# A change to a kernel

A Trainium2 kernel in raw Bass. Each change is traced through the code before it is run; then its result is given, and at the end why.

## The inputs

From the reference program:

~~~python
kernel_name = 'mk_xattn_ffn_d1_seqx_r4_336b1c'
~~~

The reference program's inputs, by name, type and shape:

~~~text
x: float32 [8, 256, 256]
ctx_1024: float32 [8, 256, 256]
L0_xattn_W_q: float32 [256, 256]
L0_xattn_W_k: float32 [256, 256]
L0_xattn_W_v: float32 [256, 256]
L0_xattn_b_v: float32 [256]
L0_xattn_W_o: float32 [256, 256]
L0_xattn_b_o: float32 [256]
L0_ffn_wg: float32 [256, 8]
L0_ffn_w1: float32 [8, 256, 1024]
L0_ffn_b1: float32 [8, 1024]
L0_ffn_w2: float32 [8, 1024, 256]
L0_ffn_b2: float32 [8, 256]
~~~

## The kernel

This version passes the check below. Parts that the changes do not touch are left out, as marked.

~~~python
# ... lines 1 to 3 stand in the diff
P = 128
F32 = mybir.dt.float32
F32R = mybir.dt.float32r
BF16 = mybir.dt.bfloat16
I32 = mybir.dt.int32
U32 = mybir.dt.uint32
ALU = mybir.AluOpType
ACT = mybir.ActivationFunctionType
AX_X = mybir.AxisListType.X
HEADS = 16
HD = 16
# ... lines 15 to 20 stand in the diff
WEIGHT_PARTS = (0, 4, 8, 9, 10)
# ... lines 22 to 27 stand in the diff
    eng.wait_ge(started, 1)
    eng.wait_ge(semaphore, value)
def attention(nc, sem, sb, persist, x, ctx_in, Wq, Wk, Wv, bv, Wo, bo, wg, w1, b1, w2, b2, xn_rows, out):
    B, S, D = x.shape
    x_all, ident, dl_all, expert_all, ps = (persist[k] for k in ("x_all", "ident", "dl_all", "expert_all", "ps"))
# ... lines 33 to 38 left out
    prob_score = ps[:, 3:6, :].rearrange("p a b -> p (a b)")
    value_bank = ps[:, 7, :]
    bank = [ps[:, 2, :], ps[:, 6, :]]
# ... lines 42 to 47 left out
    identb = sb("identb", [P, P], BF16)
    mask0 = sb("mask0", [P, HPG, P], BF16)
# ... lines 50 to 59 left out
    ve2 = sb("ve2", [P, 2, 2], F32)
    rs2 = sb("rs2", [P, 2, 2], F32)
    xT_hi = sb("xT_hi", [P, 2, S], F32R)
# ... lines 63 to 78 stand in the diff
    attn = sb("attn", [P, 2, HEADS, HD], F32)
    aT_hi = sb("aT_hi", [P, 2, S], F32R)
    aT_lo = sb("aT_lo", [P, 2, S], F32R)
    x2n = sb("x2n", [P, 2, D], F32)
    x2T = sb("x2T", [P, 2, S], F32)
# ... lines 84 to 90 left out
    const_tmp, const_ready, ones_ready, v_padded = sem("const_tmp"), sem("const_ready"), sem("ones_ready"), sem("v_padded")
    w_hi_ready, w_lo_ready = sem("w_hi_ready"), sem("w_lo_ready")
    ln1_stats, ln1_pow, xn_ready, xbo_ready = sem("ln1_stats"), sem("ln1_pow"), sem("xn_ready"), sem("xbo_ready")
    tx_done, tc_done = sem("tx_done"), sem("tc_done")
# ... lines 95 to 105 stand in the diff
    at_done, aT_hi_ready, aT_lo_ready, op_done = sem("at_done"), sem("aT_hi_ready"), sem("aT_lo_ready"), sem("op_done")
    x2_ready, ln2_stats, ln2_pow, x2n_ready, x2n_stored = (sem(n) for n in ("x2_ready", "ln2_stats", "ln2_pow", "x2n_ready", "x2n_stored"))
    x2t_done, x2T_ready, rt_done, lg_ready, top_ready, top_used = (sem(n) for n in ("x2t_done", "x2T_ready", "rt_done", "lg_ready", "top_ready", "top_used"))
# ... lines 109 to 113 left out
    def steps(eng, step):
# ... lines 115 to 117 left out
        for s in range(1, B - 3):
            step(s, s % 2)
        step(B - 3, (B - 3) % 2)
        step(B - 2, (B - 2) % 2, proj_part=False)
        step(B - 1, (B - 1) % 2, proj_part=False, max_part=False)
        step(B, B % 2, proj_part=False, max_part=False, score_part=False)
    def max_unit(u):
        g, part = divmod(u, 3)
        return (1, HPG * g + 2 * part, 2) if part < 2 else (0, HPG * g, HPG)
    def is_head(max_part, score_part):
        return max_part and not score_part
    def is_late(proj_part, score_part):
        return score_part and not proj_part
    def first(s, n):
        return isinstance(s, int) and s < n
    def weight_views(n, dst):
        if n >= 2:
            return [(dst[:, n].rearrange("p a b -> p (a b)"), w_raw[:, n].rearrange("p a b -> p (a b)"))]
        out = []
        for k in range(2):
            src = w_raw[:, n, k, :].rearrange("p (h f d) -> p f d h", f=2, d=HD)
            to = dst[:, n, k, :].rearrange("p (f d h) -> p f d h", f=2, d=HD)
            out += [(to[:, f], src[:, f]) for f in range(2)]
        return out
    block = nc.Block()
    with block:
        @block.sync
        def _(sp):
            sp.dma_start(x_all[:, 0:2, :], x_tiles[:, 0:2, :]).then_inc(x0_loaded, 16)
            sp.dma_start(c_sb[:, :, :], ctx_tiles[0]).then_inc(ctx_loaded, 16)
            sp.dma_start(w_raw[:, 0], Wq.rearrange("(k p) n -> p k n", p=P)).then_inc(wqkvo_loaded[0], 16)
            sp.dma_start(w_raw[:, 1], Wk.rearrange("(k p) n -> p k n", p=P)).then_inc(wqkvo_loaded[1], 16)
# ... lines 150 to 190 stand in the diff
        @block.gpsimd
        def _(pool):
            pool.dma_start(bv_bc[:, :], bv.rearrange("(a n) -> a n", a=1).broadcast_to([P, D])).then_inc(small_loaded, 16)
            pool.dma_start(bo_bc[:, :], bo.rearrange("(a n) -> a n", a=1).broadcast_to([P, D])).then_inc(small_loaded, 16)
            pool.dma_start(wg_sb[:, :, :], wg.rearrange("(k p) e -> p k e", p=P)).then_inc(small_loaded, 16)
            pool.memset(ident[:, :], 1.0).then_inc(const_tmp, 1)
# ... lines 197 to 206 stand in the diff
                pool.memset(mask1[:, :, :], 0.0).then_inc(const_tmp, 1)
                pool.wait_ge(const_tmp, 4)
                pool.affine_select(identb[:, :], identb[:, :], [[-1, P]], ALU.is_equal, 0.0, base=0, channel_multiplier=1).then_inc(const_ready, 1)
                pool.affine_select(mask1[:, :, :], mask1[:, :, :], [[0, 2], [-1, P]], ALU.is_gt, MASKED, base=0, channel_multiplier=1).then_inc(const_ready, 1)
                pool.affine_select(mask0[:, :, :], mask0[:, :, :], [[0, HPG], [-1, P]], ALU.is_gt, MASKED, base=0, channel_multiplier=1).then_inc(const_tmp, 1)
# ... lines 212 to 226 left out
            def powers(n, stats, mv, ve, rs, done):
                wait_alone(pool, started, stats, 4 * n + 4)
                pool.tensor_scalar(ve[:, 0, :], mv[:, :, 1], EPS, None, ALU.add).then_inc(done, 1)
                pool.tensor_scalar(ve[:, 1, :], mv[:, :, 0], -1.0, None, ALU.mult).then_inc(done, 1)
                wait_alone(pool, started, done, 4 * n + 2)
                pool.tensor_tensor(rs[:, 0, :], ve[:, 0, :], half[:, :], ALU.pow).then_inc(done, 1)
                wait_alone(pool, started, done, 4 * n + 3)
                pool.tensor_tensor(rs[:, 1, :], ve[:, 1, :], rs[:, 0, :], ALU.mult).then_inc(done, 1)
            def norm_powers(n):
                powers(n, ln1_stats, mv1, ve1, rs1, ln1_pow)
            def add_bias(n):
                pool.wait_ge(xn_ready, 2 * (n + 1))
                if first(n, 1):
# ... lines 240 to 242 left out
            def step(s, q, proj_part=True, max_part=True, score_part=True, out_part=True):
                def mask(g):
                    wait_alone(pool, started, exp_done, GROUPS * s + g + 1)
                    p0 = PT[g % 2][:, 0:HPG * S].rearrange("p (h i) -> p h i", h=HPG)
                    p1 = PT[g % 2][:, HPG * S:].rearrange("p (h i) -> p h i", h=HPG)
# ... lines 248 to 258 stand in the diff
                    mask(0)
                if is_late(proj_part, score_part):
                    mask(1)
                if out_part:
# ... lines 263 to 273 stand in the diff
                    mask(3)
            steps(pool, step)
            pool.wait_ge(const_tmp, 15)
        @block.scalar
        def _(act):
# ... lines 279 to 286 left out
            def round_weights(n):
                act.wait_ge(wqkvo_loaded[n], 16)
                for dst, src in weight_views(n, w_hi):
                    act.activation(dst, src, ACT.Copy).then_inc(w_hi_ready, 1)
            def round_bank(dst, src):
                return act.activation(dst[:, :, :].rearrange("p a b -> p (a b)"), src, ACT.Copy)
            def normalise(dst, n, mean_scale, done):
                for t in range(2):
                    x_tile = x_all[:, bass.ds(2 * n + t, 1), :].rearrange("p a m -> p (a m)")
                    act.activation(dst[:, t, :], x_tile, ACT.Identity, bias=mean_scale[:, 1, t:t + 1],
                                   scale=mean_scale[:, 0, t:t + 1]).then_inc(done, 1)
# ... lines 298 to 302 left out
            def step(s, q, proj_part=True, max_part=True, score_part=True, out_part=True):
                def exp(g):
                    act.wait_ge(b_done, GROUPS * s + g + 1)
                    if g >= 2:
                        act.wait_ge(av_done, GROUPS * s + g - 1)
                    elif not first(s, 1):
                        act.wait_ge(av_done, GROUPS * (s - 1) + g + 3)
                    act.activation(PT[g % 2][:, :], prob_score, ACT.Exp, scale=float(HD) ** -0.5).then_inc(exp_done, 1)
                def values(n):
                    act.wait_ge(av_done, GROUPS * s + 2 * n + 2)
                    if not first(s, 1):
                        act.wait_ge(ott_done, 2 * s)
                    act.activation(OT[:, 2 * n:2 * n + 2, :].rearrange("p a b -> p (a b)"), value_bank, ACT.Copy).then_inc(ot_ready, 1)
                def round_attention():
                    act.wait_ge(at_done, s)
                    round_bank(aT_hi, bank[1]).then_inc(aT_hi_ready, 1)
                def round_x():
                    act.wait_ge(tx_done, s + 3)
                    if not first(s, -1):
                        act.wait_ge(q_done, s + 2)
                    round_bank(xT_hi, bank[0]).then_inc(xT_hi_ready, 1)
                def round_context():
                    act.wait_ge(tc_done, s + 3)
                    if not first(s, -1):
                        act.wait_ge(v_done, s + 2)
                    round_bank(cT_hi, bank[0]).then_inc(cT_hi_ready, 1)
# ... lines 329 to 341 stand in the diff
                    normalise(x2n, s - 1, rs2, x2n_ready)
                def copy_x2():
                    act.wait_ge(x2t_done, s)
                    round_bank(x2T, bank[1]).then_inc(x2T_ready, 1)
                def copy_maxima():
                    act.wait_ge(nmT_done, s + 2)
# ... lines 348 to 353 stand in the diff
                    copy_maxima()
                    norm_x(s + 3)
                    round_queries()
                    round_keys()
                elif is_late(proj_part, score_part):
# ... lines 359 to 416 left out
        def _(dve):
# ... lines 418 to 425 left out
            def split_weights(n):
                for m, ((lo, src), (hi, _)) in enumerate(zip(weight_views(n, w_lo), weight_views(n, w_hi))):
                    dve.wait_ge(w_hi_ready, WEIGHT_PARTS[n] + m + 1)
                    dve.tensor_tensor(lo, src, hi.bitcast(F32), ALU.subtract).then_inc(w_lo_ready, 1)
            def split_lo(lo, hi, src, hi_ready, n, done):
# ... lines 431 to 436 stand in the diff
                    dve.max(top8[:, t, :], lg[:, t, :]).then_inc(top_ready, 1)
                wait_alone(dve, started, top_ready, 4 * n + 2)
                for t in range(2):
                    dve.max_index(idx8[:, t, :], top8[:, t, :], lg[:, t, :]).then_inc(top_ready, 1)
                dve.tensor_tensor(dl_all[:, bass.ds(2 * n, 2)], top8[:, :, 1], top8[:, :, 0], ALU.subtract).then_inc(top_used, 1)
# ... lines 442 to 444 left out
            def step(s, q, proj_part=True, max_part=True, score_part=True, out_part=True):
                def maxima(pair):
                    for u in (2 * pair, 2 * pair + 1):
                        dve.wait_ge(a_done, UNITS * (s + 1) + u + 1)
                        if u == 0 and not first(s, 0):
                            dve.wait_ge(nm_ready, 2 * (s + 1))
                        tile, h, count = max_unit(u)
                        dve.tensor_reduce(nm[:, tile, h:h + count], max_bank[u % 2].rearrange("p (h j) -> p h j", h=count),
                                          AX_X, ALU.max, negate=True).then_inc(max_done, 1)
                def normalise(t):
                    dve.wait_ge(ott_done, 2 * (s - 1) + t + 1)
                    heads = bank[1 - t].rearrange("p (h c) -> p h c", c=VW)
                    dve.reciprocal(rec[:, t, :], heads[:, :, HD]).then_inc(rec_ready, 1)
                    dve.wait_ge(rec_ready, 2 * (s - 1) + t + 1)
                    dve.tensor_tensor(attn[:, t], heads[:, :, 0:HD], rec[:, t, :].unsqueeze(2).broadcast_to([P, HEADS, HD]),
                                      ALU.mult).then_inc(norm_done, 1)
# ... lines 461 to 473 stand in the diff
                                      bv_bc[:, :].rearrange("p (h d) -> p h d", h=HEADS).unsqueeze(1).broadcast_to([P, 2, HEADS, HD]),
                                      ALU.add).then_inc(v_ready, 1)
                def add_output():
# ... lines 477 to 479 left out
                    dve.tensor_tensor(x2, bank[1].rearrange("p (t m) -> p t m", t=2), x2, ALU.add).then_inc(x2_ready, 1)
                    wait_alone(dve, started, x2_ready, s)
                    norm_stats(x2, st2, mv2, ln2_stats, s - 1)
                def next_stats():
                    if first(s, -1):
# ... lines 485 to 487 left out
                def logits():
                    dve.wait_ge(rt_done, s)
                    dve.tensor_copy(lg[:, :, :], bank[0][:, 0:2 * EXPERTS].rearrange("p (t e) -> p t e", t=2)).then_inc(lg_ready, 1)
                    top_two(s - 1)
                def split_maxima():
                    dve.wait_ge(max_done, UNITS * (s + 2))
                    if not first(s, 0):
# ... lines 495 to 509 stand in the diff
                    add_value_bias()
                    split_x()
# ... lines 512 to 517 left out
                    split_queries()
                    split_keys()
                elif is_late(proj_part, score_part):
# ... lines 521 to 541 left out
                else:
# ... lines 543 to 564 left out
                    if proj_part:
                        split_keys()
                    if first(s, -1):
# ... lines 568 to 578 left out
            steps(dve, step)
            dve.wait_ge(top_used, 3 * B)
        @block.tensor
# ... lines 582 to 592 stand in the diff
                            pe.wait_ge(max_done, UNITS * (s + 1) + u - 1)
                        tile, h0, count = max_unit(u)
                        width = (tile + 1) * P
                        for h in range(count):
                            pe.matmul(max_bank[u % 2][:, h * width:(h + 1) * width], Q[0:ROWS, h0 + h, tile * P:(tile + 1) * P],
                                      K[0:ROWS, h0 + h, 0:width], start=(h == 0), stop=False, skip_group_check=True)
                        diag = max_bank[u % 2].rearrange("p (h j) -> p h j", h=count)[:, :, tile * P:]
                        pe.matmul(diag, identb[:, :], mask1[:, :, :] if tile else mask0[:, :, :],
                                  start=False, stop=True, skip_group_check=True).then_inc(a_done, 1)
                def b_scores(g):
                    if g == 0:
                        pe.wait_ge(max_stacked, 16 * (s + 1))
                    if not (first(s, 1) and g == 0):
# ... lines 606 to 615 stand in the diff
                    pe.wait_ge(mask_done, 2 * (GROUPS * s + g + 1))
                    if g == 0:
                        pe.wait_ge(v_ready, s + 1)
                        if not first(s, 1):
# ... lines 620 to 622 left out
                    for hh in range(HPG):
                        h = HPG * g + hh
                        out = value_bank[VW * hh:VW * hh + VW, (g % 2) * S:(g % 2) * S + S]
                        pe.matmul(out, V[q][:, 0, h, :], PT[g % 2][:, hh * S:(hh + 1) * S], start=True, stop=False)
                        last = pe.matmul(out[:, P:S], V[q][:, 1, h, :], PT[g % 2][:, HPG * S + hh * P:HPG * S + (hh + 1) * P],
                                         start=False, stop=True)
                    last.then_inc(av_done, 1)
                def turn_values(t):
                    if t == 0:
                        pe.wait_ge(ot_ready, 2 * s)
                        if not (isinstance(s, int) and s > B - 1):
                            pe.wait_ge(nmT_ready, s + 1)
# ... lines 635 to 638 left out
                    for g in range(GROUPS):
                        last = pe.transpose(bank[1 - t][:, g * P:(g + 1) * P], OT[:, g, t * P:(t + 1) * P], ident[:, :])
                    last.then_inc(ott_done, 1)
                def turn(to, tile, done):
                    for k in range(2):
                        for t in range(2):
                            last = pe.transpose(to[:, k * S + t * P:k * S + (t + 1) * P], tile(t)[:, k * P:(k + 1) * P], ident[:, :])
                    last.then_inc(done, 1)
                def turn_x():
# ... lines 648 to 654 left out
                    turn(bank[0], lambda t: xn[:, t, :], tx_done)
                def turn_context():
                    pe.wait_ge(ctx_loaded, 16 * (s + 3))
                    pe.wait_ge(xT_lo_ready, s + 3)
                    turn(bank[0], lambda t: c_sb[:, t, :], tc_done)
                def turn_attention():
                    pe.wait_ge(norm_done, 2 * s)
                    turn(bank[1], lambda t: attn[:, t].rearrange("p h d -> p (h d)"), at_done)
# ... lines 663 to 681 stand in the diff
                        m = 0
                        for k in range(2):
                            for w, a in ((w_hi, hi), (w_lo, hi), (w_hi, lo)):
                                m += 1
                                last = pe.matmul(to[:, f * S:(f + 1) * S], w[:, n, k, f * P:(f + 1) * P], a[:, k, :],
                                                 start=(m == 1), stop=(m == 6))
                    last.then_inc(done, 1)
                def project(to, n, hi, lo, done):
                    for t in range(2):
                        m = 0
                        for k in range(2):
                            for a, w in ((hi, w_hi), (lo, w_hi), (hi, w_lo)):
                                m += 1
                                last = pe.matmul(to[:, t * D:(t + 1) * D], a[:, k, t * P:(t + 1) * P], w[:, n, k, :],
                                                 start=(m == 1), stop=(m == 6))
                    last.then_inc(done, 1)
                def queries():
                    pe.wait_ge(xT_lo_ready, s + 3)
                    if first(s, -1):
                        pe.wait_ge(w_lo_ready, WEIGHT_PARTS[1])
                    elif out_part:
                        pe.wait_ge(x2_ready, s)
# ... lines 704 to 710 stand in the diff
                    if first(s, -1):
                        pe.wait_ge(w_lo_ready, WEIGHT_PARTS[2])
# ... lines 713 to 719 stand in the diff
                    pe.wait_ge(aT_lo_ready, s)
                    project(bank[1], 3, aT_hi, aT_lo, op_done)
                def router():
                    pe.wait_ge(x2T_ready, s)
# ... lines 724 to 730 stand in the diff
                        for k in range(2):
                            last = pe.matmul(bank[0][:, t * EXPERTS:(t + 1) * EXPERTS], x2T[:, k, t * P:(t + 1) * P],
                                             wg_sb[:, k, :], start=(k == 0), stop=(k == 1))
                    last.then_inc(rt_done, 1)
                if is_head(max_part, score_part):
# ... lines 736 to 744 left out
                elif is_late(proj_part, score_part):
# ... lines 746 to 839 left out
def experts(nc, sem, sb, persist, out, w1, b1, w2, b2, xn_rows):
    E, D, H = w1.shape
    T = xn_rows.shape[0]
    TILES = T // P
    KT = TOPK * TILES
    CAP = TOPK * T // E
    ST = CAP // P
    SLOTS = E * ST
    C = H // P
    ident, dl_all, expert_all, ps = (persist[k] for k in ("ident", "dl_all", "expert_all", "ps"))
# ... lines 850 to 862 left out
    row = sb("row", [P, SLOTS], F32)
# ... lines 864 to 869 left out
    part = sb("part", [P, 3, KT], BF16)
    rest = sb("rest", [P, 2, KT], F32)
# ... lines 872 to 894 left out
    xt_done, xt_hi_ready, xt_lo_ready = sem("xt_done"), sem("xt_hi_ready"), sem("xt_lo_ready")
# ... lines 896 to 911 left out
    def static(e, n):
        return isinstance(e, int) and e >= n
    block = nc.Block()
    with block:
        @block.sync
        def _(sp):
            def step(e, q, it):
                if static(e, E - 2):
# ... lines 920 to 925 stand in the diff
                sp.dma_start(b1_sb[q][:, :], b1[e + 2].rearrange("(p c) -> p c", p=P)).then_inc(biases_loaded[q], 16)
                wait_alone(sp, started, biased, 2 * (e + 1))
                sp.dma_start(b2_bc[q][:, :], b2[bass.ds(e + 2, 1), :].broadcast_to([P, D])).then_inc(biases_loaded[q], 16)
            steps(step)(sp)
            for q in range(2):
                sp.wait_ge(scattered[q], 16 * ST * (E // 2))
        @block.gpsimd
        def _(pool):
            def gather(e, q):
                wait_alone(pool, started, gidx_ready, e + 1)
                if not (isinstance(e, int) and e < 2):
                    wait_alone(pool, started, xt_done, e - 1)
# ... lines 938 to 955 left out
            for n in range(3):
                pool.tensor_tensor(in_gate[:, :, n, :], eq[:, :, :], part[:, n, :].unsqueeze(2).broadcast_to([P, KT, SLOTS]), ALU.mult).then_inc(in_gate_ready, 1)
            steps(step)(pool)
        @block.scalar
        def _(act):
# ... lines 961 to 969 left out
            def turn_rows(e, q):
                act.wait_ge(xt_done, e + 1)
# ... lines 972 to 994 left out
        def _(dve):
# ... lines 996 to 1035 left out
            def weights_part(e, q, n):
                dve.wait_ge(wh_ready, 4 * e + n + 1)
                if n < 2:
                    dve.tensor_tensor(w1_lo[q][:, n].rearrange("p c j -> p j c"), raw1[q][:, n, :].rearrange("p (j c) -> p j c", c=C),
                                      w1_hi[q][:, n].rearrange("p c j -> p j c").bitcast(F32), ALU.subtract).then_inc(wl_ready, 1)
                else:
                    k = n - 2
                    dve.tensor_tensor(w2_lo[q][:, 4 * k:4 * k + 4], raw2[q][:, 4 * k:4 * k + 4],
                                      w2_hi[q][:, 4 * k:4 * k + 4].bitcast(F32), ALU.subtract).then_inc(wl_ready, 1)
            def turn_rows(e, q):
                for k in range(2):
                    dve.wait_ge(xt_hi_ready, 2 * e + k + 1)
                    dve.tensor_tensor(XT_lo[q][:, k, :], xt_bank[:, k, :], XT_hi[q][:, k, :].bitcast(F32), ALU.subtract).then_inc(xt_lo_ready, 1)
            def step(e, q, it):
                if not static(e, E - 2):
                    dve.wait_ge(xt_done, e + 1)
                    dve.tensor_copy(gather_idx[q][:, :], from_row[:, bass.ds(ST * (e + 2), ST)]).then_inc(gidx_ready, 1)
                for c in range(C):
# ... lines 1054 to 1058 left out
                    dve.tensor_tensor(h_lo[c % 4][:, :], hr[c % 2][:, :], h_hi[c % 4][:, :].bitcast(F32), ALU.subtract).then_inc(hl_ready, 1)
# ... lines 1060 to 1083 left out
            for n in range(3):
                dve.tensor_copy(part[:, n, :], left).then_inc(gate_parts, 1)
                if n < 2:
                    dve.wait_ge(gate_parts, 2 * n + 1)
                    dve.tensor_tensor(rest[:, n, :], left, part[:, n, :], ALU.subtract).then_inc(gate_parts, 1)
# ... lines 1089 to 1093 left out
        def _(pe):
# ... lines 1095 to 1099 left out
            for n in range(KT):
                if n % 8 == 0:
                    pe.wait_ge(placed_b, n // 8 + 2)
                last = pe.matmul(ps[:, 1, 0:2 * SLOTS], in_slot[:, n, :], in_tile[:, n].rearrange("p a g -> p (a g)"),
                                 start=(n == 0), stop=(n == KT - 1))
            last.then_inc(table_done, 1)
            def turn_rows(e, q, it):
# ... lines 1107 to 1110 left out
                for j in range(ST):
                    pe.wait_ge(gathered[q][j], 16 * (it + 1))
                    for k in range(2):
                        last = pe.transpose(xt_bank[:, k, j * P:(j + 1) * P], Xg[q][:, j, k * P:(k + 1) * P], ident[:, :])
                last.then_inc(xt_done, 1)
            def step(e, q, it):
                def layer1(c):
# ... lines 1118 to 1124 left out
                    for k in range(2):
                        if c == 0:
                            pe.wait_ge(xt_lo_ready, 2 * e + k + 1)
                        for w, a in ((w1_hi, XT_hi), (w1_lo, XT_hi), (w1_hi, XT_lo)):
                            n += 1
                            last = pe.matmul(h_bank[c % 4], w[q][:, k, c, :], a[q][:, k, :], start=(n == 1), stop=(n == 6))
                    last.then_inc(h_done, 1)
                def layer2(c):
# ... lines 1133 to 1135 left out
                    for j in range(ST):
                        for n, (a, w) in enumerate(((h_hi, w2_hi), (h_lo, w2_hi), (h_hi, w2_lo))):
                            last = pe.matmul(y_bank[j // 2][:, (j % 2) * D:(j % 2 + 1) * D], a[c % 4][:, j * P:(j + 1) * P], w[q][:, c, :],
                                             start=(c == 0 and n == 0 and j % 2 == 0), stop=(c == C - 1 and n == 2), skip_group_check=True)
                    last.then_inc(f2_part, 1)
# ... lines 1141 to 1143 left out
                for c in range(C):
# ... lines 1145 to 1147 left out
                    if c == C - 4 and isinstance(e, int) and e < 1:
                        pe.wait_ge(in_gate_ready, 3)
                        pe.wait_ge(hr_ready, 5)
                        for n in range(KT):
                            last = pe.matmul(h_bank[0][:, 0:3 * SLOTS], in_slot[:, n, :], in_gate[:, n].rearrange("p a g -> p (a g)"),
# ... lines 1153 to 1158 left out
def program(nc, x, ctx_1024, Wq, Wk, Wv, bv, Wo, bo, wg, w1, b1, w2, b2, out):
    B, S, D = x.shape
    T = B * S
    C = w1.shape[2] // P
    KT = TOPK * T // P
    with ExitStack() as ctx:
        def sem(name):
            return ctx.enter_context(nc.semaphore(name))
        def sb(name, shape, dt):
            return ctx.enter_context(nc.sbuf_tensor(name, shape, dt))
        xn_rows = nc.dram_tensor("xn_rows", [T, D], F32, kind="Internal").ap()
        persist = {
            "x_all": sb("x_all", [P, T // P, D], F32),
            "ident": sb("ident", [P, P], F32),
# ... lines 1173 to 1186 left out
            "ps": ctx.enter_context(nc.psum_tensor("ps", [P, 8, 512], F32)),
# ... lines 1188 to 1191 left out
        for part, args in ((attention, (x, ctx_1024, Wq, Wk, Wv, bv, Wo, bo, wg, w1, b1, w2, b2, xn_rows, out)),
                           (experts, (out, w1, b1, w2, b2, xn_rows))):
            with ExitStack() as own:
                part(nc, sem, lambda n, s, d: own.enter_context(nc.sbuf_tensor(n, s, d)), persist, *args)
_INS = ['x', 'ctx_1024', 'L0_xattn_W_q', 'L0_xattn_W_k', 'L0_xattn_W_v', 'L0_xattn_b_v', 'L0_xattn_W_o', 'L0_xattn_b_o',
        'L0_ffn_wg', 'L0_ffn_w1', 'L0_ffn_b1', 'L0_ffn_w2', 'L0_ffn_b2']
def kernel(**inputs):
# ... lines 1199 to 1204 left out
    for name in _INS:
        a = _np.ascontiguousarray(inputs[name])
        arrays[f"in_{name}_dram"] = a
        args.append(nc.dram_tensor(f"in_{name}_dram", a.shape, _mybir.dt.from_np(a.dtype), kind="ExternalInput").ap())
# ... lines 1209 to 1212 left out
~~~

## The check

Each version is built for the chip and then run in the instruction-level simulator with its race detector on. The run must end, and the outputs must be finite and agree with the reference within bounds. A version can fail by a data race, a semaphore race, a deadlock, NaN or inf, wrong values, a read of memory that it has not written, or a refusal by the build. The simulator fills memory that was never written with NaN and refuses most reads of bytes that still belong to an earlier tile. The race detector takes semaphore waits and drains, with what follows from them, as order. Queue order serves between TensorE's matmuls and transposes, except in the row-tile case below; on another engine it does not order a compute instruction's write after an earlier compute instruction's read, whatever the distance. It also counts as data races, when nothing orders them, two engines on one PSUM bank and 32-partition quadrant, reads included; two matmuls from different row tiles of one tiling mode into one bank and quadrant; and two Pool instructions in which different Q7 cores both read or both write the same 16 partitions, the cores being counted from each operand's start partition. A wait on an engine's compute instruction covers its earlier compute instructions. Most reads of SBUF or PSUM bytes last written under another tensor's name are refused, padding included.

## Change 1, to the kernel above

~~~diff
--- before.py
+++ after.py
@@ -1,3 +1,4 @@
+import struct
 from contextlib import ExitStack
 import concourse.bass as bass
 from concourse import mybir
@@ -15,6 +16,7 @@
 HPG = 4
 GROUPS = HEADS // HPG
 VW = 32
+PARTS = P // HD
 ROWS = P - 2
 EPS = 1e-5
 MASKED = -1e38
@@ -22,6 +24,10 @@
 UNITS = 3 * GROUPS
 EXPERTS = 8
 TOPK = 2
+BUFS = 3
+Q_PARTS = "hhhmml"
+K_PARTS = "hmlhmh"
+ONES = struct.unpack("<f", b"\x80\x3f" * 2)[0]
 def wait_alone(eng, started, semaphore, value):
     if not isinstance(value, int):
         value = eng.to_reg(value)
@@ -63,16 +69,16 @@
     xT_lo = sb("xT_lo", [P, 2, S], F32R)
     cT_hi = sb("cT_hi", [P, 2, S], F32R)
     cT_lo = sb("cT_lo", [P, 2, S], F32R)
-    q_hi = sb("q_hi", [P, 2, S], F32R)
-    q_lo = sb("q_lo", [P, 2, S], F32R)
-    k_hi = sb("k_hi", [P, 2, S], F32R)
-    k_lo = sb("k_lo", [P, 2, S], F32R)
-    Qs = [sb(f"Qs{q}", [P, HEADS, S], F32R) for q in range(2)]
-    Ks = [sb(f"Ks{q}", [P, HEADS, S], F32R) for q in range(2)]
+    q_part = {c: sb(f"q_{c}", [P, 2, S], BF16) for c in "hml"}
+    k_part = {c: sb(f"k_{c}", [P, 2, S], BF16) for c in "hml"}
+    q_rest = sb("q_rest", [P, 2, S], F32)
+    k_rest = sb("k_rest", [P, 2, S], F32)
+    Qs = [sb(f"Qs{b}", [P, HEADS, S], BF16) for b in range(BUFS)]
+    Ks = [sb(f"Ks{b}", [P, HEADS, S], BF16) for b in range(BUFS)]
     V = [sb(f"V{q}", [P, 2, HEADS, VW], F32) for q in range(2)]
     nm = sb("nm", [P, 2, HEADS], F32)
-    nm_s = sb("nm_s", [P, 2, 2, HEADS], F32R)
-    nmT = sb("nmT", [2 * HEADS, S], F32)
+    nm_s = sb("nm_s", [P, 2, 2, HEADS], BF16)
+    nmT = sb("nmT", [2 * HEADS, S], BF16)
     PT = [sb(f"PT{g}", [P, HPG * (S + P)], F32) for g in range(2)]
     OT = sb("OT", [P, GROUPS, S], F32)
     rec = sb("rec", [P, 2, HEADS], F32)
@@ -95,11 +101,12 @@
     xT_hi_ready, xT_lo_ready = sem("xT_hi_ready"), sem("xT_lo_ready")
     cT_hi_ready, cT_lo_ready = sem("cT_hi_ready"), sem("cT_lo_ready")
     q_done, k_done, v_done = sem("q_done"), sem("k_done"), sem("v_done")
-    q_hi_ready, q_lo_ready = sem("q_hi_ready"), sem("q_lo_ready")
-    k_hi_ready, k_lo_ready = sem("k_hi_ready"), sem("k_lo_ready")
+    q_h_ready, q_rest_ready, q_m_ready, q_l_ready = (sem(f"q_{n}_ready") for n in ("h", "rest", "m", "l"))
+    k_h_ready, k_rest_ready, k_m_ready, k_l_ready = (sem(f"k_{n}_ready") for n in ("h", "rest", "m", "l"))
     v_ready = sem("v_ready")
     q_stacked, k_stacked, max_stacked = sem("q_stacked"), sem("k_stacked"), sem("max_stacked")
-    q_zeroed = [sem(f"q_zeroed{q}") for q in range(2)]
+    q_zeroed = [sem(f"q_zeroed{b}") for b in range(BUFS)]
+    k_filled = [sem(f"k_filled{b}") for b in range(BUFS)]
     a_done, max_done, nm_ready, nmT_done, nmT_ready = (sem(n) for n in ("a_done", "max_done", "nm_ready", "nmT_done", "nmT_ready"))
     b_done, exp_done, mask_done, av_done, ot_ready = (sem(n) for n in ("b_done", "exp_done", "mask_done", "av_done", "ot_ready"))
     ott_done, rec_ready, norm_done = sem("ott_done"), sem("rec_ready"), sem("norm_done")
@@ -150,41 +157,39 @@
             sp.dma_start(w_raw[:, 2], Wv.rearrange("(k p) n -> p k n", p=P)).then_inc(wqkvo_loaded[2], 16)
             sp.dma_start(w_raw[:, 3], Wo.rearrange("(k p) n -> p k n", p=P)).then_inc(wqkvo_loaded[3], 16)
             sp.dma_start(x_all[:, 2:, :], x_tiles[:, 2:, :]).then_inc(x_loaded, 16)
-            def stack(dst, row, src, done):
-                sp.dma_start(dst[row:row + HD, :, :].rearrange("d (h f) t -> d h (f t)", f=2).bitcast(F32),
-                             src[:, :, :].rearrange("p f t -> p (f t)").bitcast(F32)).then_inc(done, 16)
+            def stack(dst, parts, which, src, done):
+                for part, c in enumerate(parts):
+                    if c == which:
+                        rows = dst[part::PARTS, :, :]
+                        sp.dma_start(rows.rearrange("d (h f) t -> d h (f t)", f=2),
+                                     src[:, :, :].rearrange("p f t -> p (f t)")).then_inc(done, 16)
             def step(s, q, proj_part=True, max_part=True, score_part=True, out_part=True):
-                def stack_maxima():
-                    wait_alone(sp, started, nmT_ready, s + 2)
-                    sp.dma_start(Qs[1 - q][ROWS:ROWS + 2, :, :].bitcast(F32),
-                                 nmT[:, :]).then_inc(max_stacked, 16)
-                if proj_part and not (isinstance(s, int) and s + 3 >= B):
-                    wait_alone(sp, started, tc_done, s + 3)
+                to = (s + 2) % BUFS
+                if proj_part and s + 3 < B:
+                    sp.wait_ge(tc_done, s + 3)
                     sp.dma_start(c_sb[:, :, :], ctx_tiles[s + 3]).then_inc(ctx_loaded, 16)
+                if proj_part:
+                    if s + 2 < BUFS:
+                        sp.wait_ge(q_zeroed[to], 1)
+                        sp.wait_ge(k_filled[to], 1)
+                    else:
+                        sp.wait_ge(b_done, GROUPS * s)
+                    sp.wait_ge(q_h_ready, s + 3)
+                    stack(Qs[to], Q_PARTS, "h", q_part["h"], q_stacked)
+                    sp.wait_ge(q_m_ready, s + 3)
+                    stack(Qs[to], Q_PARTS, "m", q_part["m"], q_stacked)
+                    sp.wait_ge(q_l_ready, s + 3)
+                    stack(Qs[to], Q_PARTS, "l", q_part["l"], q_stacked)
+                    sp.wait_ge(k_h_ready, s + 3)
+                    stack(Ks[to], K_PARTS, "h", k_part["h"], k_stacked)
+                    sp.wait_ge(k_m_ready, s + 3)
+                    stack(Ks[to], K_PARTS, "m", k_part["m"], k_stacked)
+                    sp.wait_ge(k_l_ready, s + 3)
+                    stack(Ks[to], K_PARTS, "l", k_part["l"], k_stacked)
                 if out_part:
-                    wait_alone(sp, started, x2n_ready, 2 * s)
+                    sp.wait_ge(x2n_ready, 2 * s)
                     sp.dma_start(xn_tiles[s - 1], x2n[:, :, :]).then_inc(x2n_stored, 16)
                     sp.dma_start(out_tiles[s - 1], x_all[:, bass.ds(2 * (s - 1), 2), :]).then_inc(x2_stored, 16)
-                if is_head(max_part, score_part):
-                    stack_maxima()
-                if proj_part:
-                    if first(s, 0):
-                        sp.wait_ge(ones_ready, 2 * (s + 2) + 1)
-                        sp.wait_ge(q_zeroed[q], 1)
-                    else:
-                        wait_alone(sp, started, b_done, GROUPS * (s + 1))
-                    sp.wait_ge(q_hi_ready, s + 3)
-                    stack(Qs[q], 0, q_hi, q_stacked)
-                    stack(Qs[q], 2 * HD, q_hi, q_stacked)
-                    sp.wait_ge(q_lo_ready, s + 3)
-                    stack(Qs[q], HD, q_lo, q_stacked)
-                    wait_alone(sp, started, k_hi_ready, s + 3)
-                    stack(Ks[q], 0, k_hi, k_stacked)
-                    stack(Ks[q], HD, k_hi, k_stacked)
-                    sp.wait_ge(k_lo_ready, s + 3)
-                    stack(Ks[q], 2 * HD, k_lo, k_stacked)
-                if max_part and score_part:
-                    stack_maxima()
             steps(sp, step)
             sp.wait_ge(x2n_stored, 16 * (B + 1))
             sp.wait_ge(x2_stored, 16 * B)
@@ -197,10 +202,21 @@
             pool.wait_ge(const_tmp, 1)
             pool.affine_select(ident[:, :], ident[:, :], [[-1, P]], ALU.is_equal, 0.0, base=0, channel_multiplier=1).then_inc(const_ready, 1)
             def buffer_constants(q):
-                pool.memset(Ks[q][:, :, :].bitcast(F32), 1.0).then_inc(ones_ready, 1)
                 pool.memset(V[q][:, :, :, HD:], 0.0).then_inc(v_padded, 1)
                 pool.wait_ge(v_padded, q + 1)
                 pool.memset(V[q][:, :, :, HD:HD + 1], 1.0).then_inc(ones_ready, 1)
+            def fill_keys(b):
+                pool.memset(Ks[b][:, :, :].rearrange("p h t -> p (h t)").bitcast(F32), ONES).then_inc(k_filled[b], 1)
+            def zero_queries(b):
+                pool.memset(Qs[b][:, :, :].rearrange("p h t -> p (h t)").bitcast(F32), 0.0).then_inc(q_zeroed[b], 1)
+            def split_rest(rest, part, rest_ready, m_ready, l_ready, stacked, n):
+                pool.wait_ge(rest_ready, n + 1)
+                if n >= 1:
+                    pool.wait_ge(stacked, 96 * n)
+                pool.tensor_copy(part["m"][:, :, :].rearrange("p a b -> p (a b)"), rest[:, :, :].rearrange("p a b -> p (a b)")).then_inc(m_ready, 1)
+                pool.wait_ge(m_ready, n + 1)
+                pool.tensor_tensor(part["l"][:, :, :].rearrange("p a b -> p (a b)"), rest[:, :, :].rearrange("p a b -> p (a b)"),
+                                   part["m"][:, :, :].rearrange("p a b -> p (a b)"), ALU.subtract).then_inc(l_ready, 1)
             def mask_constants():
                 pool.memset(identb[:, :], 1.0).then_inc(const_tmp, 1)
                 pool.memset(mask0[:, :, :], 0.0).then_inc(const_tmp, 1)
@@ -248,11 +264,18 @@
                     pool.affine_select(p0[:, :, 0:1], p0[:, :, 0:1], [[0, HPG], [0, 1]], ALU.is_ge, 0.0, base=0, channel_multiplier=-1)
                     pool.affine_select(p0[:, :, 1:P], p0[:, :, 1:P], [[0, HPG], [1, P - 1]], ALU.is_gt, 0.0, base=1, channel_multiplier=-1).then_inc(mask_done, 1)
                     pool.affine_select(p1, p1, [[0, HPG], [1, P]], ALU.is_gt, 0.0, base=0, channel_multiplier=-1).then_inc(mask_done, 1)
-                if first(s, -1):
+                def split_queries():
+                    split_rest(q_rest, q_part, q_rest_ready, q_m_ready, q_l_ready, q_stacked, s + 2)
+                def split_keys():
+                    split_rest(k_rest, k_part, k_rest_ready, k_m_ready, k_l_ready, k_stacked, s + 2)
+                if s == -2:
                     norm_powers(0)
+                    fill_keys(0)
                 if proj_part:
                     add_bias(s + 2)
-                if first(s, -1):
+                if s == -2:
+                    split_queries()
+                    split_keys()
                     buffer_constants(0)
                     mask_constants()
                 if score_part:
@@ -263,11 +286,20 @@
                     powers(s - 1, ln2_stats, mv2, ve2, rs2, ln2_pow)
                 if score_part and not is_late(proj_part, score_part):
                     mask(1)
-                if proj_part and not (isinstance(s, int) and s + 3 >= B):
+                if s == -1:
+                    norm_powers(2)
+                if proj_part and s > -2:
+                    split_queries()
+                    split_keys()
+                if proj_part and s != -1 and s + 3 < B:
                     norm_powers(s + 3)
-                if first(s, -1):
+                if s == -2:
+                    zero_queries(1)
+                    fill_keys(1)
                     buffer_constants(1)
-                    pool.memset(Qs[1][:, :, :].bitcast(F32), 0.0).then_inc(q_zeroed[1], 1)
+                if s == -1:
+                    fill_keys(2)
+                    zero_queries(2)
                     routing_constants()
                 if score_part:
                     mask(2)
@@ -329,13 +361,13 @@
                 def round_queries():
                     act.wait_ge(q_done, s + 3)
                     if not first(s, -1):
-                        act.wait_ge(q_stacked, 48 * (s + 2))
-                    round_bank(q_hi, bank[1]).then_inc(q_hi_ready, 1)
+                        act.wait_ge(q_stacked, 96 * (s + 2))
+                    round_bank(q_part["h"], bank[1]).then_inc(q_h_ready, 1)
                 def round_keys():
                     act.wait_ge(k_done, s + 3)
                     if not first(s, -1):
-                        act.wait_ge(k_stacked, 48 * (s + 2))
-                    round_bank(k_hi, bank[0]).then_inc(k_hi_ready, 1)
+                        act.wait_ge(k_stacked, 96 * (s + 2))
+                    round_bank(k_part["h"], bank[0]).then_inc(k_h_ready, 1)
                 def normalise_x2():
                     act.wait_ge(ln2_pow, 4 * s)
                     act.wait_ge(x2n_stored, 16 * s)
@@ -348,6 +380,8 @@
                     if not first(s, 0):
                         act.wait_ge(max_stacked, 16 * (s + 1))
                     act.activation(nmT[:, :], bank[1][0:2 * HEADS, 0:S], ACT.Copy).then_inc(nmT_ready, 1)
+                    wait_alone(act, started, nmT_ready, s + 2)
+                    act.dma_start(Qs[(s + 1) % BUFS][ROWS:ROWS + 2, :, :], nmT[:, :]).then_inc(max_stacked, 16)
                 if is_head(max_part, score_part):
                     round_x()
                     round_context()
@@ -431,6 +465,12 @@
                 dve.wait_ge(hi_ready, n)
                 dve.tensor_tensor(lo[:, :, :].rearrange("p a b -> p (a b)"), src,
                                   hi[:, :, :].rearrange("p a b -> p (a b)").bitcast(F32), ALU.subtract).then_inc(done, 1)
+            def rest(dst, src, h, h_ready, l_ready, n, done):
+                dve.wait_ge(h_ready, n + 1)
+                if n >= 1:
+                    dve.wait_ge(l_ready, n)
+                dve.tensor_tensor(dst[:, :, :].rearrange("p a b -> p (a b)"), src,
+                                  h[:, :, :].rearrange("p a b -> p (a b)"), ALU.subtract).then_inc(done, 1)
             def top_two(n):
                 wait_alone(dve, started, lg_ready, n + 1)
                 for t in range(2):
@@ -461,13 +501,13 @@
                 if first(s, -1):
                     dve.wait_ge(x0_loaded, 16)
                     norm_stats(x_all[:, 0:2, :], st1, mv1, ln1_stats, 0)
-                    dve.memset(Qs[0][:, :, :].bitcast(F32), 0.0).then_inc(q_zeroed[0], 1)
+                    dve.memset(Qs[0][:, :, :].rearrange("p h t -> p (h t)").bitcast(F32), 0.0).then_inc(q_zeroed[0], 1)
                     split_weights(0)
                     split_weights(1)
                 def add_value_bias():
                     dve.wait_ge(v_done, s + 2)
                     if first(s, 1):
-                        dve.wait_ge(ones_ready, 2 * (s + 2))
+                        dve.wait_ge(ones_ready, s + 2)
                         dve.wait_ge(small_loaded, 48)
                     dve.tensor_tensor(V[1 - q][:, :, :, 0:HD],
                                       bank[0].rearrange("p (t h d) -> p t h d", t=2, h=HEADS),
@@ -495,15 +535,15 @@
                         dve.wait_ge(nmT_done, s + 1)
                     dve.tensor_copy(nm_s[:, :, 0, :], nm[:, :, :]).then_inc(nm_ready, 1)
                     dve.wait_ge(nm_ready, 2 * (s + 1) + 1)
-                    dve.tensor_tensor(nm_s[:, :, 1, :], nm[:, :, :], nm_s[:, :, 0, :].bitcast(F32), ALU.subtract).then_inc(nm_ready, 1)
+                    dve.tensor_tensor(nm_s[:, :, 1, :], nm[:, :, :], nm_s[:, :, 0, :], ALU.subtract).then_inc(nm_ready, 1)
                 def split_x():
                     split_lo(xT_lo, xT_hi, bank[0], xT_hi_ready, s + 3, xT_lo_ready)
                 def split_context():
                     split_lo(cT_lo, cT_hi, bank[0], cT_hi_ready, s + 3, cT_lo_ready)
                 def split_queries():
-                    split_lo(q_lo, q_hi, bank[1], q_hi_ready, s + 3, q_lo_ready)
+                    rest(q_rest, bank[1], q_part["h"], q_h_ready, q_l_ready, s + 2, q_rest_ready)
                 def split_keys():
-                    split_lo(k_lo, k_hi, bank[0], k_hi_ready, s + 3, k_lo_ready)
+                    rest(k_rest, bank[0], k_part["h"], k_h_ready, k_l_ready, s + 2, k_rest_ready)
                 def split_attention():
                     split_lo(aT_lo, aT_hi, bank[1], aT_hi_ready, s, aT_lo_ready)
                 if is_head(max_part, score_part):
@@ -582,11 +622,11 @@
         def _(pe):
             def step(s, q, proj_part=True, max_part=True, score_part=True, out_part=True):
                 def a_scores(pair):
-                    Q, K = Qs[1 - q], Ks[1 - q]
+                    Q, K = Qs[(s + 1) % BUFS], Ks[(s + 1) % BUFS]
                     for u in (2 * pair, 2 * pair + 1):
                         if u == 0:
-                            pe.wait_ge(q_stacked, 48 * (s + 2))
-                            pe.wait_ge(k_stacked, 48 * (s + 2))
+                            pe.wait_ge(q_stacked, 96 * (s + 2))
+                            pe.wait_ge(k_stacked, 96 * (s + 2))
                             if first(s, 0):
                                 pe.wait_ge(const_ready, 4)
                         if not (first(s, 0) and u < 2):
@@ -606,10 +646,10 @@
                         pe.wait_ge(exp_done, GROUPS * s + g)
                     for hh in range(HPG):
                         h = HPG * g + hh
-                        pe.matmul(prob_score[:, hh * S:(hh + 1) * S], Ks[q][:, h, 0:P], Qs[q][:, h, :], start=True, stop=True)
+                        pe.matmul(prob_score[:, hh * S:(hh + 1) * S], Ks[s % BUFS][:, h, 0:P], Qs[s % BUFS][:, h, :], start=True, stop=True)
                     for hh in range(HPG):
                         h = HPG * g + hh
-                        last = pe.matmul(prob_score[:, HPG * S + hh * P:HPG * S + (hh + 1) * P], Ks[q][:, h, P:S], Qs[q][:, h, P:S],
+                        last = pe.matmul(prob_score[:, HPG * S + hh * P:HPG * S + (hh + 1) * P], Ks[s % BUFS][:, h, P:S], Qs[s % BUFS][:, h, P:S],
                                          start=True, stop=True)
                     last.then_inc(b_done, 1)
                 def values(g):
@@ -663,19 +703,19 @@
                 def turn_x2():
                     pe.wait_ge(x2n_ready, 2 * s)
                     if proj_part:
-                        pe.wait_ge(q_lo_ready, s + 3)
+                        pe.wait_ge(q_rest_ready, s + 3)
                     turn(bank[1], lambda t: x2n[:, t, :], x2t_done)
                 def turn_maxima():
                     pe.wait_ge(nm_ready, 2 * (s + 2))
                     if out_part:
                         pe.wait_ge(lg_ready, s)
                     elif score_part:
-                        pe.wait_ge(k_lo_ready, s + 3)
+                        pe.wait_ge(k_rest_ready, s + 3)
                     else:
-                        pe.wait_ge(k_lo_ready, s + 2)
+                        pe.wait_ge(k_rest_ready, s + 2)
                     for t in range(2):
-                        last = pe.transpose(bank[1][0:2 * HEADS, t * P:(t + 1) * P],
-                                            nm_s[:, t].rearrange("p a h -> p (a h)").bitcast(F32), ident[:, :])
+                        last = pe.matmul(bank[1][0:2 * HEADS, t * P:(t + 1) * P], nm_s[:, t].rearrange("p a h -> p (a h)"), identb[:, :],
+                                         start=True, stop=True)
                     last.then_inc(nmT_done, 1)
                 def project_turned(to, n, hi, lo, done):
                     for f in range(2):
@@ -704,7 +744,7 @@
                     elif first(s, 0):
                         pe.wait_ge(nmT_ready, s + 2)
                     else:
-                        pe.wait_ge(q_lo_ready, s + 2)
+                        pe.wait_ge(q_rest_ready, s + 2)
                     project_turned(bank[1], 0, xT_hi, xT_lo, q_done)
                 def keys():
                     pe.wait_ge(cT_lo_ready, s + 3)
@@ -713,7 +753,7 @@
                     project_turned(bank[0], 1, cT_hi, cT_lo, k_done)
                 def project_values():
                     if first(s, 1):
-                        pe.wait_ge(k_lo_ready, s + 2)
+                        pe.wait_ge(k_rest_ready, s + 2)
                         pe.wait_ge(w_lo_ready, WEIGHT_PARTS[4])
                     project(bank[0], 2, cT_hi, cT_lo, v_done)
                 def outputs():
@@ -724,7 +764,7 @@
                     if first(s, 2):
                         pe.wait_ge(small_loaded, 48)
                     if proj_part:
-                        pe.wait_ge(k_lo_ready, s + 3)
+                        pe.wait_ge(k_rest_ready, s + 3)
                     elif max_part:
                         pe.wait_ge(v_ready, s + 2)
                     for t in range(2):
@@ -920,6 +960,7 @@
                     return
                 sp.wait_ge(wh_ready, 4 * (e + 1))
                 wait_alone(sp, started, wl_ready, 4 * (e + 1))
+                wait_alone(sp, started, xt_done, e + 1)
                 sp.dma_start(raw1[q][:, :, :], w1[e + 2].rearrange("(k p) h -> p k h", p=P)).then_inc(weights_loaded[q], 16)
                 sp.dma_start(raw2[q][:, :, :], w2[e + 2].rearrange("(p c) m -> p c m", p=P)).then_inc(weights_loaded[q], 16)
                 wait_alone(sp, started, hr_ready, C * (e + 1))
~~~

### Trace

1. The diff, hunk by hunk.
 - Adds `struct`, `PARTS` = 8, `BUFS` = 3, `Q_PARTS`, `K_PARTS`, `ONES`.
 - Splits q and k into three BF16 parts plus an F32 rest. `Qs`/`Ks` become three BF16 buffers each; `nm_s` and `nmT` become BF16.
 - New semaphores for h, rest, m, l; `k_filled`.
 - SP: six stacks per operand on strided partitions, a new order, and no maxima DMA.
 - Pool: fills, zeroes, `split_rest`, placement of `norm_powers`.
 - ACT: 96-based waits, and the maxima DMA.
 - DVE: `rest` replaces `split_lo` for q and k; `ones_ready` counts change.
 - PE: mod-3 buffers, `rest_ready` waits, maxima turned by a matmul.
 - Experts: SP waits on `xt_done` before `raw1`.

2. Row layout. `dst[part::PARTS]` over 128 rows gives rows part, part+8, ..., part+120, sixteen rows. Parts 0..5 leave residues 6 and 7, whose last rows are 126 and 127, which is `ROWS:ROWS + 2`. Weight columns are ordered (f d h), so source partition d*8+h maps to (d, h), matching destination [16, 8, 512] from [128, 512]. Do the parts pair? hhhmml against hmlhmh gives hh, hm, hl, mh, mm, lh, about the full product. In `a_scores`, rows 6, 14, ..., 118 and 7, ..., 119 hold zero queries against ones, adding nothing. Rows 126 and 127 are outside `0:ROWS`. Values hold.

3. `ONES` is the float with bytes 80 3f 80 3f, so a 4-byte memset through the F32 view writes two BF16 ones per word. The view covers 4096 BF16 as 2048 words. Bytes stay under the names `Ks{b}` and `Qs{b}`. All 128 rows of each buffer are written before the stacks: `k_filled[to]` and `q_zeroed[to]` are awaited for s = -2, -1, 0, with `to` = 0, 1, 2. Writers: DVE zeroes 0, Pool fills 0, and Pool does both for 1 at s=-2 and for 2 at s=-1. None is missing.

4. Buffer reuse. At s=1, `to` = 0 and SP waits `b_done` ≥ 4, which is batch 0's four groups. At s=4 it waits 16, batches 0..3, and `to` = 0 last held batch 3. The last projecting step, B-3, follows the same formula. `a_scores` of that batch precedes its `b_scores` through `max_stacked`. So WAR is closed for PE reads.

5. Maxima DMA. `copy_maxima` at s handles batch s+1, written to `Qs[(s + 1) % BUFS]`. Its issue follows `wait_alone(act, started, nmT_ready, s + 2)`, so the ACT write has finished. Rewriting `nmT` waits `max_stacked` ≥ 16*(s+1): at s=0 that is 16, the first DMA. Could it race with the zeroing or the old `b_scores`? `nmT_done` follows `a_scores`, which waits `q_stacked` 96*(s+2), which follows SP's waits on those. Ordered. Row a*16+h of `nmT` goes to row 126+a, head h.

6. Stacking counts. Six DMAs by 16 give 96 per batch. Can increments of batch n+1 satisfy a wait for 96*(n+1) early? Those stacks need `q_h_ready` n+2, and ACT writes that part only after `q_stacked` 96*(n+1). Only full totals are awaited. The k side matches.

7. Part buffers. Pool writes m after `stacked` 96*n, which follows SP's wait on `q_l_ready` n, hence after Pool's own read of m. The l write waits `m_ready` n+1, covering the read of m. DVE's `rest` waits `l_ready` n before overwriting; Pool's two reads of `rest` have ended. ACT's rewrite of h follows `q_stacked`, which follows the DVE read via rest and m. Each same-engine hazard has a semaphore, rather than queue order alone.

8. PSUM. DVE reads the projection bank after `h_ready`, so ACT has finished with it. `turn_x2`, `turn_maxima`, `queries`, `project_values` and `router` wait on `q_rest_ready` or `k_rest_ready` with the old counts, before reusing the bank. Pool reads SBUF rests only. The Trainium skill forbids Pool in PSUM, and no new Pool operand lies there.

9. `turn_maxima`: BF16 `nm_s[:, t]` [128, 32] against `identb` gives [32, 128] in fp32, a transpose. `identb` is ordered by PE's earlier `const_ready` 4 wait. BF16 hi plus lo rounds the shift to about 16 bits; the rounding is common to a query row and cancels on division.

10. Deadlock at s=-1: ACT's printed head order is `copy_maxima`, `norm_x(s + 3)`, `round_queries`. It needs powers 2 before q_h of batch 1, and Pool runs `norm_powers(2)` before `split_queries`. In the passing code DVE's `split_queries` waits for that rounding too, so stats 2 already precede it. Closed.

11. At s=-2 Pool runs the splits before `norm_powers(1)`; ACT normalising batch 1 before `round_queries` or `round_keys` would close a cycle. From s=0 Pool puts the splits between `mask(1)` and `mask(2)`; PE projecting keys after `values(2)` would close a cycle. Both orders sit in left-out lines. Nothing printed forms a cycle.

12. SP now stores x2n after the stacks. `normalise_x2` at s waits `x2n_stored` 16*s, fed by step s-1, so no stack of step s awaits its own store. `tc_done` s+3 needs `ctx_loaded` of the previous step. `ones_ready` now rises once per V buffer, and the waits are 1 at s=-1 and 2 at s=0, as needed.

13. Experts: `xt_done` e+1 is expert e's own turn, which does not need `raw1` of e+2. The DVE waits on the same value. It adds order only.

14. Legality: matmul pairs are both BF16. `rest` has one PSUM and one SBUF input. Space falls: `Qs`/`Ks` shrink from 64 KiB to 48 KiB per partition, and the parts grow by 2 KiB. The strided DMA puts its partition step in dim 0; for DMA the skill objects only to partition steps in later dims.

15. No printed line yields a fault. The riskiest access is the refill of the rotating `Qs[to]`, closed by `sp.wait_ge(b_done, GROUPS * s)`. The remaining exposure is a slot deadlock in the unseen step orders and the strided destinations. The forecast is a pass.

Verdict before the run: it passes the check (chance of passing: 73 in 100).

### Result

The version passed the check. It also gave the right result on a Trainium2 chip.

## Why change 1 passed

A near version deadlocked:

~~~text
DeadlockException: Deadlock detected!
simulate(): machine quiescent with 5 timeline(s) still parked — deadlock:
  Core 0: PL waits for DVE, DVE waits for ACT, ACT waits for PL.
  Core 0: PL is stuck at I-318 (EventSemaphore, just before kernel.py:216): q_rest_ready (Sem133) is 1 and must be >= 2. DVE I-1219 (TensorTensor, kernel.py:470) would add 1, but comes 1 instruction after I-1218, where DVE is stuck; 6 more instructions would add to it.
[cut]
~~~

From that version to this one:

~~~diff
--- before.py
+++ after.py
@@ -287,8 +287,10 @@
                 if score_part and not is_late(proj_part, score_part):
                     mask(1)
+                if s == -1:
+                    norm_powers(2)
                 if proj_part and s > -2:
                     split_queries()
                     split_keys()
-                if proj_part and s + 3 < B:
+                if proj_part and s != -1 and s + 3 < B:
                     norm_powers(s + 3)
                 if s == -2:
~~~

The tightest place is Pool's order at `s == -1`. ACT's printed head order is `copy_maxima()`, `norm_x(s + 3)`, `round_queries()`, so ACT needs batch 2's norm powers before it rounds batch 1's queries. Pool's `split_queries()` needs those queries: `pool.wait_ge(rest_ready, n + 1)` with n = s + 2 = 1 asks for 2. DVE produces that rest only after `q_h_ready`, which ACT raises in `round_queries()`. The version holds because `if s == -1: norm_powers(2)` stands before the two splits.

The near version ran `norm_powers(s + 3)` after them. Its run shows Pool at I-318 with `q_rest_ready (Sem133) is 1 and must be >= 2`, DVE stuck one instruction before the TensorTensor I-1219, and the loop "PL waits for DVE, DVE waits for ACT, ACT waits for PL". The message as printed, which is cut, does not name ACT's semaphore; by the printed order it is likely `ln1_pow`, in `norm_x`.

The deciding rule comes from the code and the message: an engine issues its stream in order, so a blocked wait holds back every later instruction, here the powers ACT needs. The count 2 places Pool at s = -1. Under the fix, the stats of batch 2 must precede DVE's `split_queries()`; the unprinted DVE order allowed this in the passing code too, where that split already waited for ACT's rounding after `norm_x`.

The trace in hindsight. Step 10 decided it: it found that ACT needs powers 2 before q_h of batch 1 and that Pool runs `norm_powers(2)` first, the same loop that the near run closed.

The recounts agree: 6 × 16 = 96 per batch, 4096 BF16 as 2048 words, 64 to 48 KiB, and parts from 8 to 10 KiB.

Step 15 ranks the refill of `Qs[to]` as riskiest; the near run broke at step 10's place instead. Step 11 rested on left-out orders for s = -2 and s from 0; the simulator pass settles those as free of deadlock. In step 12, the source of the first 16 on `x2n_stored` is not printed. The chip run supports the strided destinations doubted in step 15.

To carry over. When a change makes an engine wait in mid-step for another engine's result, follow the wait back through each engine's in-order stream, and check at the head step that nothing the chain needs is issued later on the waiting engine.
